# A change to a kernel

A Trainium2 kernel in raw Bass. Each change is traced through the code before it is run; then its result is given, and at the end why.

## The inputs

The reference program's inputs, by name, type and shape:

~~~text
x: float32 [16, 128, 256]
ctx_1024: float32 [16, 128, 256]
fside_BxSxS2_0: float32 [16, 128, 128]
L0_attn_W_in: float32 [1024, 256]
L0_attn_conv_w: float32 [512, 4]
L0_attn_conv_b: float32 [512]
L0_attn_W_xproj: float32 [544, 512]
L0_attn_D: float32 [512]
L0_attn_W_out: float32 [256, 512]
L0_xattn_Wk: float32 [16, 16]
L0_xattn_Wq: float32 [16, 16]
L0_xattn_Wv: float32 [16, 16]
L0_ffn_gate_w: float32 [256, 32]
L0_ffn_gate_b: float32 [32]
L0_ffn_w1: float32 [32, 256, 1024]
L0_ffn_b1: float32 [32, 1024]
L0_ffn_w2: float32 [32, 1024, 256]
L0_ffn_b2: float32 [32, 256]
L1_attn_Wq: float32 [256, 256]
L1_attn_Wk: float32 [256, 256]
L1_attn_Wv: float32 [256, 256]
L1_attn_Wo: float32 [256, 256]
L1_attn_bo: float32 [256]
L1_xattn_Wq: float32 [256, 256]
L1_xattn_bq: float32 [256]
L1_xattn_Wk: float32 [256, 256]
L1_xattn_bk: float32 [256]
L1_xattn_Wv: float32 [256, 256]
L1_xattn_bv: float32 [256]
L1_xattn_beta_risk: float32 []
L1_xattn_beta_prio: float32 []
L1_xattn_beta_impl: float32 []
L1_ffn_ln1_w: float32 [256]
L1_ffn_ln2_w: float32 [256]
L1_ffn_wqkv: float32 [384, 256]
L1_ffn_wo: float32 [256, 256]
L1_ffn_gate_w: float32 [8, 256]
L1_ffn_w13: float32 [8, 1024, 256]
L1_ffn_w2: float32 [8, 256, 512]
~~~

## The kernel

This version passes the check below. Parts that the changes do not touch are left out, as marked.

~~~python
from contextlib import ExitStack
import numpy as np
import concourse.bass as bass
from concourse import mybir
F32 = mybir.dt.float32
BF16 = mybir.dt.bfloat16
I32 = mybir.dt.int32
U32 = mybir.dt.uint32
ALU = mybir.AluOpType
ACT = mybir.ActivationFunctionType
AX = mybir.AxisListType.X
P = 128
NSEQ = 16
D = 256
KD = D // P
NTH = 2
GS = 2
GT = GS * P
RS = NTH * GS
RT = RS * P
NROUND = NSEQ // RS
NBANK = 8 // NTH
NU = 8
NH, HD = 16, 16
DI = 512
KI = DI // P
DSTATE = 16
E0, F0 = 32, 1024
CAP = 154
E1, F1 = 8, 512
R1 = NSEQ * P + P
NT1 = NSEQ * P * 2 // P + E1
NEG = -1.0e30
LN_EXP = "natural_log_exp_and_others"
POLY = [-0.037, 0.481, -2.3, 4.917, -1.791]
RING = 4
NB = 8
ND = 8
DCONST = [(0, 8), (8, 24), (24, 88), (88, 88 + NT1), (88 + NT1, 88 + 2 * NT1)]
STOP = None
LAG_C, LAG_A1, LAG_A2 = 1, 0, 1
LAG_U = 2
class Lane:
    def __init__(self, eng, sem, step=1):
        self.eng, self.sem, self.step, self.count, self.seen = eng, sem, step, 0, {}
    def mark(self, ins):
        self.count += self.step
        ins.then_inc(self.sem, self.step)
        return (self, self.count)
    def need(self, *marks):
        for m in marks:
            if m is not None and self.seen.get(m[0], 0) < m[1]:
                self.eng.wait_ge(m[0].sem, m[1])
                self.seen[m[0]] = m[1]
class Core:
    def __init__(self, nc, ctx):
        self.nc, self.ctx = nc, ctx
        self.pe = Lane(nc.tensor, self.sem("pe"))
        self.dve = Lane(nc.vector, self.sem("dve"))
        self.act = Lane(nc.scalar, self.sem("act"))
        self.pool = Lane(nc.gpsimd, self.sem("pool"))
        self.sp = Lane(nc.sync, self.sem("sp"))
        self.lanes = [self.pe, self.dve, self.act, self.pool, self.sp]
        self.streams = []
        self.ps = ctx.enter_context(nc.psum_tensor("ps", [P, 8, 512], F32))
        self.bank_read = [None] * 8
    def sem(self, name):
        return self.ctx.enter_context(self.nc.semaphore("s_" + name))
    def stream(self, name, reset=True):
        s = Lane(None, self.sem(name), 16)
        if reset:
            self.streams.append(s)
        return s
    def new_epoch(self):
        for lane in self.lanes:
            lane.need((lane, lane.count))
        for s in self.streams:
            self.sp.need((s, s.count))
        self.nc.all_engine_barrier()
        for x in self.lanes + self.streams:
            if x.count:
                self.nc.sync.sem_clear(x.sem)
            x.count = 0
        for x in self.lanes:
            x.seen = {}
        self.bank_read = [None] * 8
        self.nc.all_engine_barrier()
    def transposes(self, bank, pairs, ident, *marks):
        self.pe.need(self.bank_read[bank], *marks)
        for col, src in pairs:
            n = src.shape[0]
            ins = self.nc.tensor.transpose(self.ps[0:src.shape[1], bank, col:col + n], src, ident[0:n, 0:n])
        return self.pe.mark(ins)
    def products(self, bank, parts, *marks):
        self.pe.need(self.bank_read[bank], *marks)
        for col, w, x in parts:
            for k in range(len(w)):
                out = self.ps[0:w[k].shape[-1], bank, col:col + x[k].shape[-1]]
                ins = self.nc.tensor.matmul(out, w[k], x[k], start=(k == 0), stop=(k == len(w) - 1), skip_group_check=True)
        return self.pe.mark(ins)
def alternate(threads, lag=0):
    for _ in alternately(threads, lag):
        pass
def alternately(threads, lag=0):
    threads, turn = list(threads), 0
    starts = {t: lag * n for n, t in enumerate(threads)}
    while threads:
        turn += 1
        for t in [t for t in threads if turn > starts[t]]:
            try:
                next(t)
            except StopIteration:
                threads.remove(t)
        yield
class Thread:
    def __init__(self, n, nc, ctx, prefix):
        self.n, self.nc, self.ctx, self.prefix = n, nc, ctx, prefix
        self.copy = ""
        self.banks = [NBANK * n + b for b in range(NBANK)]
        self.seqs = slice(GS * n, GS * n + GS)
        self.tok = slice(GT * n, GT * n + GT)
    def sb(self, name, shape, dt=F32, ctx=None):
        name = self.prefix + name + str(self.n) + self.copy
        return (ctx or self.ctx).enter_context(self.nc.sbuf_tensor(name, shape, dt))
    def common(self):
        self.xg = self.sb("xg", [P, GS, D])
        self.xn = self.sb("xn", [P, GS, D])
        self.xt = self.sb("xt", [P, KD, GT])
        self.st, self.mv = self.sb("st", [P, GS, 6]), self.sb("mv", [P, GS, 2])
        self.ve, self.rs, self.r2, self.ss = (self.sb(x, [P, GS]) for x in ("ve", "rs", "r2", "ss"))
        self.ao = self.sb("ao", [P, GS, D])
    def for_attention(self, ctx, spare=None):
        sb = lambda name, shape: self.sb(name, shape, F32, ctx)
        self.qt, self.kp = sb("qt", [P, KD, GT]), sb("kp", [P, KD, 4, GT])
        self.vv = sb("vv", [P, GS, NH, 32])
        self.units = [Unit(ch, self, sb, spare) for ch in range(KD)]
class Unit:
    def __init__(self, ch, t, sb, spare):
        self.ch, self.t, self.banks = ch, t, t.banks[2 * ch:2 * ch + 2]
        name = lambda x: x + "ab"[ch]
        big = lambda x: next(spare) if spare and ch else sb(name(x), [P, NU, P])
        self.d, self.pt = big("d"), big("pt")
        self.os = sb(name("os"), [P, 2 * P])
        self.mx, self.rz = sb(name("mx"), [P, NU]), sb(name("rz"), [P, NU])
        if spare:
            self.ee, self.ll = big("ee"), self.pt
            self.zz, self.en, self.po, self.gt = (sb(name(x), [P, NU]) for x in ("zz", "en", "po", "gt"))
def layernorm(c, t, con, x_ready, xn_free=None, want_t=True, out=None):
    nc, dve = c.nc, c.dve
    out = t.xn if out is None else out
    dve.need(x_ready, xn_free)
    for s in range(GS):
# ... lines 153 to 183 left out
def transpose_rows(c, t, con, x, ready, scale=None):
# ... lines 185 to 188 left out
    if scale is None:
        m = act.mark(nc.scalar.activation(t.xt[:, :, :], c.ps[:, b, :], ACT.Copy))
    else:
        for k in range(KD):
            m = act.mark(nc.scalar.activation(t.xt[:, k, :], c.ps[:, b, GT * k:GT * k + GT], ACT.Copy, scale=scale[:, k:k + 1]))
    c.bank_read[b] = m
    yield
    return m
def by_channel(c, bank, w, x, ready):
    return c.products(bank, [(GT * ch, [w[:, k, P * ch:P * ch + P] for k in range(KD)], [x[:, k, :] for k in range(KD)])
                             for ch in range(KD)], *ready)
def by_token(c, bank, w, x, ready):
    n = w.shape[-1]
    return c.products(bank, [(n * s, [x[:, k, P * s:P * s + P] for k in range(w.shape[1])], [w[:, k, :] for k in range(w.shape[1])])
                             for s in range(GS)], *ready)
def head_keys(c, kp, src, par, mark):
    nc, act = c.nc, c.act
    act.need(mark)
    for j in range(4):
        m = act.mark(nc.scalar.activation(kp[:, :, j, :], src.rearrange("p (c t) -> p c t", c=KD), ACT.Copy, scale=par[:, j:j + 1]))
    return m
def attention(c, t, con, make_v, ready, mask=None, temperature=None):
    nc, pe, dve, act = c.nc, c.pe, c.dve, c.act
    def unit(u, s, v_ok):
# ... lines 213 to 216 left out
        if mask is not None:
            for b in (b0, b1):
                nc.tensor.matmul(c.ps[:, b, :], con["ident_bf"], mask, start=True, stop=True, skip_group_check=True)
        for b in range(2):
            ins = nc.tensor.matmul(c.ps[:, b0 + b, :], t.qt[64 * b:64 * b + 64, ch, tok],
                                   t.kp[64 * b:64 * b + 64, ch, :, tok], start=(mask is None), stop=True,
                                   tile_position=(64 * b, 0), skip_group_check=True)
# ... lines 224 to 229 left out
        c.bank_read[b0] = c.bank_read[b1] = m
# ... lines 231 to 238 left out
        act.need(tr)
        m = act.mark(nc.scalar.activation(u.pt[:, :, :], both, ACT.Copy))
        c.bank_read[b0] = c.bank_read[b1] = m
        yield
        pe.need(m, v_ok, c.bank_read[b0])
        for n in range(NU):
            r, at = n % 4, n // 4
            ins = nc.tensor.matmul(c.ps[32 * r:32 * r + 32, b0, P * at:P * at + P], t.vv[:, s, NU * ch + n, :],
                                   u.pt[:, n, :], start=True, stop=True, tile_position=(0, 32 * r), skip_group_check=True)
        m = pe.mark(ins)
        act.need(m)
        m = act.mark(nc.scalar.activation(u.os[:, :], c.ps[:, b0, 0:2 * P], ACT.Copy))
        c.bank_read[b0] = m
        yield
        m = c.transposes(b1, [(P * at, u.os[:, P * at:P * at + P]) for at in range(2)], con["ident"], m)
        ot = c.ps[:, b1, 0:2 * P].rearrange("p (h e) -> p h e", e=32)
        dve.need(m)
# ... lines 256 to 259 left out
        c.bank_read[b1] = u.done = m
        yield
    v_ok = [make_v(s) for s in range(GS)]
    yield
    def half(u):
        for s in range(GS):
            yield from unit(u, s, v_ok[s])
    yield from alternately((half(u) for u in t.units), LAG_U)
    return max((u.done for u in t.units), key=lambda m: m[1])
class Router:
    def __init__(self, c, ctx, con, prefix, n_exp):
        def sb(name, shape, dt=F32):
            return ctx.enter_context(c.nc.sbuf_tensor(prefix + name, shape, dt))
        self.c, self.con, self.n_exp = c, con, n_exp
        self.lg = sb("lg", [P, RS, n_exp])
        self.m8, self.i8 = sb("m8", [P, RS, 8]), sb("i8", [P, RS, 8], U32)
        self.gap, self.den = sb("gap", [P, RS]), sb("den", [P, RS])
        self.idx, self.w, self.pos = sb("idx", [P, RS, 2]), sb("w", [P, RS, 2]), sb("pos", [P, RS, 2])
        self.oh, self.pr = sb("oh", [P, RS, 2, n_exp]), sb("pr", [P, RS, 2, n_exp])
        self.ohs = sb("ohs", [P, RS, n_exp], BF16)
# ... lines 280 to 317 left out
        by = c.ps[:, b, 0:RS * n_exp].rearrange("p (s e) -> p s e", e=n_exp)
        for k in range(2):
            m = dve.mark(nc.vector.tensor_tensor(self.pr[:, :, k, :], self.oh[:, :, k, :], by, ALU.mult))
        c.bank_read[b] = m
# ... lines 322 to 327 left out
def phase_a(c, con, dram, persist, s_zero, load_ahead):
    nc, pe, dve, act, pool, sp = c.nc, c.pe, c.dve, c.act, c.pool, c.sp
    with ExitStack() as ctx:
        def sb(name, shape, dt=F32):
            return ctx.enter_context(nc.sbuf_tensor("a_" + name, shape, dt))
# ... lines 333 to 343 left out
        slot, gidx = sb("slot", [P, RS, 2], U32), sb("gidx", [P, RS, 2], U32)
        gwt = sb("gwt", [P, RS, 2])
        router = Router(c, ctx, con, "a_", E0)
        threads = [Thread(n, nc, ctx, "a_") for n in range(NTH)]
        for t in threads:
            t.common()
            t.rows = t.sb("rows", [P, GS, D])
# ... lines 351 to 360 left out
        x_all = persist["x"]
        s_ct, s_disp = c.stream("a_ct"), c.stream("a_disp", reset=False)
        def dispatch():
            for s in range(RS):
                for k in range(2):
                    s_disp.mark(nc.gpsimd.indirect_dma_start(
                        out=dram["xe"], out_offset=bass.IndirectOffsetOnAxis(ap=slot[:, s, k:k + 1], axis=0),
                        in_=threads[s // GS].rows[:, s % GS, :], in_offset=None, bounds_check=E0 * CAP - 1, oob_is_err=False))
        def gated_block(t, x_in):
            ba, bb, bc_, bd_ = t.banks
            _, xt_ok = yield from layernorm(c, t, con, x_in)
# ... lines 372 to 440 left out
            return a
        def cross_attention(t, x_in, ct_in):
            ba, bb, bc_, bd_ = t.banks
            ctt = ct[:, :, t.tok]
# ... lines 445 to 456 left out
            def make_v(s):
                r = c.products(bd_, [(P * ch, [ctt[:, ch, P * s:P * s + P]], [bd[:, 2, :]]) for ch in range(KD)], ct_in)
                act.need(r, vz)
                a = act.mark(nc.scalar.activation(t.vv[:, s, :, 0:HD], c.ps[:, bd_, 0:D].rearrange("p (h e) -> p h e", e=HD), ACT.Copy))
                c.bank_read[bd_] = a
                return a
# ... lines 463 to 465 left out
        def routing(rnd):
# ... lines 467 to 474 left out
            dve.mark(nc.vector.tensor_copy(persist["gidx"][:, bass.ds(rnd * RS, RS), :], sidx[:, :, :]))
            nc.gpsimd.wait_ge(s_zero.sem, s_zero.count)
            pool.need(a)
            dispatch()
            a = dve.mark(nc.vector.tensor_scalar(over[:, :, :], over[:, :, :], -1.0, 1.0, ALU.mult, ALU.add))
            dve.need(a, w)
            dve.mark(nc.vector.tensor_tensor(persist["gwt"][:, bass.ds(rnd * RS, RS), :], router.w[:, :, :], over[:, :, :], ALU.mult))
        def a_round(rnd, before=None):
# ... lines 483 to 486 left out
                def block(t):
                    t.copy = "_first" if before is None else ""
                    t.xb = t.sb("xb", [P, KI, GS, P + 3], F32, inner)
                    t.xc, t.sz, t.t1 = (t.sb(name, [P, KI, GT], F32, inner) for name in ("xc", "sz", "t1"))
                    t.cs, t.bc = t.sb("cs", [DSTATE, GT], F32, inner), t.sb("bc", [DSTATE, GT], F32, inner)
                    t.pad = pool.mark(nc.gpsimd.memset(t.xb[:, :, :, 0:3], 0.0))
                    m = act.mark(nc.scalar.activation(t.xg[:, :, :], x_all[:, bass.ds(rnd * RS + GS * t.n, GS), :], ACT.Copy))
                    ready[t.n] = yield from gated_block(t, m)
# ... lines 495 to 499 left out
            with ExitStack() as inner:
                def cross(t):
# ... lines 502 to 507 left out
                    if before is not None:
                        nc.vector.wait_ge(s_disp.sem, (before + 1) * (16 * 2 * RS))
                    _, xt_ok = yield from layernorm(c, t, con, x, out=t.rows)
                    b = t.banks[1]
# ... lines 512 to 523 left out
def v_constants(c, t):
    c.pool.mark(c.nc.gpsimd.memset(t.vv[:, :, :, HD + 1:32], 0.0))
    return c.pool.mark(c.nc.gpsimd.memset(t.vv[:, :, :, HD:HD + 1], 1.0))
def phase_b(c, con, dram, ring, s_ring):
    nc, pe, dve, act, pool, sp = c.nc, c.pe, c.dve, c.act, c.pool, c.sp
    w1r, w2r = ring
    MF = F0 // P
    TAIL = CAP - P
    with ExitStack() as ctx:
        def sb(name, shape, dt=F32):
            return ctx.enter_context(nc.sbuf_tensor("b_" + name, shape, dt))
# ... lines 535 to 546 left out
        s_x, s_y = c.stream("b_x", reset=False), [c.stream("b_y0"), c.stream("b_y1")]
# ... lines 548 to 552 left out
        def load_rows(first):
            s_x.mark(nc.sync.dma_start(xe[:, :, :], xe_rows[0:P, bass.ds(first, NB), :]))
            s_x.mark(nc.sync.dma_start(xe2[:, :, :], xe_rows[P:CAP, bass.ds(first, NB), :]))
        def experts(first, it, refill):
            nc.tensor.wait_ge(s_x.sem, (it + 1) * 32)
            b_in = act.mark(nc.scalar.activation(b1l[:, :, :], b1[:, bass.ds(first, NB), :], ACT.Copy))
            b_in = act.mark(nc.scalar.activation(b2l[:, :, :], b2[:, bass.ds(first, NB), :], ACT.Copy))
# ... lines 560 to 564 left out
            def turn_in(e):
                pe.need(c.bank_read[4])
                for k in range(KD):
                    nc.tensor.transpose(c.ps[:, 4, CAP * k:CAP * k + P], xe[:, e, k:D:KD], con["ident"])
                    t = nc.tensor.transpose(c.ps[:, 4, CAP * k + P:CAP * k + CAP], xe2[:, e, k:D:KD], con["ident"][0:TAIL, 0:TAIL])
                t = pe.mark(t)
                if e == NB - 1 and refill == NB:
                    sp.need(t)
                    load_rows(first + NB)
                dve.need(t, xt_read[e - 2] if e >= 2 else None)
                xt_ok[e] = dve.mark(nc.vector.tensor_copy(xet[:, e % 2, :, :], c.ps[:, 4, 0:KD * CAP].rearrange("p (k t) -> p k t", k=KD)))
                c.bank_read[4] = xt_ok[e]
            def up(e):
                slot = e % RING
                pe.need(xt_ok[e])
                nc.tensor.wait_ge(s_ring[slot].sem, it * (32 * NB // RING) + 32 * (e // RING + 1))
                act.need(down_ok[e - 2] if e >= 2 else None)
                for m in range(MF):
                    b = (m // 2) % 4
                    if m % 2 == 0:
                        pe.need(c.bank_read[b])
                    for k in range(KD):
                        ins = nc.tensor.matmul(c.ps[:, b, CAP * (m % 2):CAP * (m % 2) + CAP], w1r[:, slot, k, m:F0:MF],
                                               xet[:, e % 2, k, :], start=(k == 0), stop=(k == KD - 1), skip_group_check=True)
                    if m % 2 == 1:
                        r = pe.mark(ins)
                        act.need(r)
                        for q in (m - 1, m):
                            a = act.mark(nc.scalar.activation(ht[:, e % 2, q, :], c.ps[:, b, CAP * (q % 2):CAP * (q % 2) + CAP],
                                                              ACT.Gelu, bias=b1l[:, e, q:q + 1]))
                        c.bank_read[b] = a
                xt_read[e] = r
                h_ok[e] = a
            def down(e):
                slot = e % RING
                pe.need(h_ok[e], c.bank_read[5])
                for j in range(KD):
                    for m in range(MF):
                        ins = nc.tensor.matmul(c.ps[:, 5, CAP * j:CAP * j + CAP], w2r[:, slot, m, P * j:P * j + P],
                                               ht[:, e % 2, m, :], start=(m == 0), stop=(m == MF - 1), skip_group_check=True)
                down_ok[e] = pe.mark(ins)
                dve.need(down_ok[e], turned[e - 2] if e >= 2 else None)
                for j in range(KD):
                    a = dve.mark(nc.vector.tensor_scalar(yt[:, e % 2, j, :], c.ps[:, 5, CAP * j:CAP * j + CAP], b2l[:, e, j:j + 1], None, ALU.add))
                c.bank_read[5] = a
                yt_ok[e] = a
                if e < refill:
                    sp.need(down_ok[e])
                    load_expert(c, dram, ring, s_ring, slot, first + e + RING)
# ... lines 614 to 642 left out
def load_expert(c, dram, ring, s_ring, slot, e):
    nc = c.nc
    s_ring[slot].mark(nc.sync.dma_start(ring[0][:, slot:slot + 1, :, :].rearrange("p e k f -> p e (k f)"),
                                        dram["w1"].rearrange("e (p k) f -> p e (k f)", p=P)[:, bass.ds(e, 1), :]))
    s_ring[slot].mark(nc.sync.dma_start(ring[1][:, slot:slot + 1, :, :].rearrange("p e m d -> p e (m d)"),
                                        dram["w2"].rearrange("e (p m) d -> p e (m d)", p=P)[:, bass.ds(e, 1), :]))
class Gathers:
    def __init__(self, c, sb, persist, table, name):
        self.c, self.persist, self.table = c, persist, table
        self.idx = sb(name + "_gi", [P, RS, 2], U32)
        self.rows = sb(name + "_g", [P, RS, 2, D])
        self.stream = c.stream(name + "_gather", reset=False)
    def fetch(self, rnd, *free):
        c, nc = self.c, self.c.nc
        c.dve.need(*free)
        m = c.dve.mark(nc.vector.tensor_copy(self.idx[:, :, :], self.persist["gidx"][:, bass.ds(rnd * RS, RS), :]))
        c.pool.need(m, *free)
        for s in range(RS):
            for k in range(2):
                self.stream.mark(nc.gpsimd.indirect_dma_start(
                    out=self.rows[:, s, k, :], out_offset=None, in_=self.table,
                    in_offset=bass.IndirectOffsetOnAxis(ap=self.idx[:, s, k:k + 1], axis=0)))
    def wait(self, lane, rounds):
        lane.eng.wait_ge(self.stream.sem, rounds * (16 * 2 * RS))
def rms_rows(c, t, x, out, ready, free=None):
    nc, dve, act = c.nc, c.dve, c.act
# ... lines 669 to 679 left out
def phase_c(c, con, dram, persist, spare):
    nc, pe, dve, act, pool, sp = c.nc, c.pe, c.dve, c.act, c.pool, c.sp
    with ExitStack() as ctx:
        def sb(name, shape, dt=F32):
            return ctx.enter_context(nc.sbuf_tensor("c_" + name, shape, dt))
# ... lines 685 to 690 left out
        rows = sb("rows", [P, 2, D])
# ... lines 692 to 696 left out
        gwl = sb("gwl", [P, RS, 2])
# ... lines 698 to 700 left out
        gath = Gathers(c, sb, persist, dram["ye"], "c")
        threads = [Thread(n, nc, ctx, "c_") for n in range(NTH)]
        for t in threads:
            t.common()
            t.rows = t.sb("rows", [P, GS, D])
# ... lines 706 to 724 left out
        x_all = persist["x"]
        s_ct, s_disp = c.stream("c_ct"), c.stream("c_disp", reset=False)
        def dispatch():
            for s in range(RS):
                for k in range(2):
                    s_disp.mark(nc.gpsimd.indirect_dma_start(
                        out=dram["xd"], out_offset=bass.IndirectOffsetOnAxis(ap=slot[:, s, k:k + 1], axis=0),
                        in_=threads[s // GS].rows[:, s % GS, :], in_offset=None))
        def values(t, w, x_ok, copy):
            b = t.banks[3]
            def make_v(s):
                r = c.products(b, [(0, [t.xt[:, k, P * s:P * s + P] for k in range(KD)], [w[:, k, :] for k in range(KD)])], x_ok)
                act.need(r)
                a = act.mark(copy(s, b))
                c.bank_read[b] = a
                return a
            return make_v
        def temperature():
# ... lines 743 to 778 left out
            return exponents
        def causal_attention(t, x_in):
            ba, bb, bc_, bd_ = t.banks
            _, xt_ok = yield from layernorm(c, t, con, x_in)
# ... lines 783 to 793 left out
            done = yield from attention(c, t, con, make_v, (q_ok, k_ok), mask=con["mask"], temperature=temperature())
            xt_ok = yield from transpose_rows(c, t, con, t.ao, done)
            r = by_token(c, bb, wa[:, 3, :, :], t.xt, (xt_ok,))
            yield
            flat = t.xg[:, :, :].rearrange("p s d -> p (s d)")
# ... lines 799 to 801 left out
            dve.need(a)
            return dve.mark(nc.vector.tensor_tensor(t.xg[:, :, :], t.xg[:, :, :], rows[:, 0:1, :].to_broadcast([P, GS, D]), ALU.add))
        def cross_attention(t, x_in, ct_in):
            ba, bb, bc_, bd_ = t.banks
            ctt = ct[:, :, t.tok]
# ... lines 807 to 813 left out
            v_ok = dve.mark(nc.vector.tensor_tensor(t.ao[:, :, :], c.ps[:, bd_, :].rearrange("p (s d) -> p s d", s=GS),
                                                    rows[:, 1:2, :].to_broadcast([P, GS, D]), ALU.add))
            c.bank_read[bd_] = v_ok
            _, xt_ok = yield from layernorm(c, t, con, x_in)
            r = by_channel(c, bb, wc[:, 0, :, :], t.xt, (xt_ok,))
            yield
            dve.need(r)
# ... lines 821 to 841 left out
            act.need(r)
            p_ok = act.mark(nc.scalar.activation(t.units[0].pt[:, 0:GS, :].rearrange("p h k -> p (h k)"), c.ps[:, ba, 0:GT], ACT.Copy))
            c.bank_read[ba] = p_ok
            dve.need(z)
# ... lines 846 to 854 left out
            return a
        def rotary_attention(t, x_in):
            ba, bb, bc_, bd_ = t.banks
            u_ok, _ = yield from layernorm(c, t, con, x_in, want_t=False)
            h_ok = yield from rms_rows(c, t, t.xn, t.ao, u_ok, (pe, pe.count))
            xt_ok = yield from transpose_rows(c, t, con, t.ao, h_ok, scale=cols[:, 2, :])
            keys = t.units[0].ee[:, 0:2 * GS, :]
            for what, dst in ((0, t.qt[:, :, :].rearrange("p c (s l) -> p (c s) l", l=P)), (1, keys)):
                r0 = by_channel(c, bb, wf[:, 2 * what, :, :], t.xt, (xt_ok,))
                r1 = by_channel(c, bc_, wf[:, 2 * what + 1, :, :], t.xt, (xt_ok,))
                yield
                tmp = t.units[0].ll[:, 0:2 * GS, :]
# ... lines 867 to 880 left out
            yield
            make_v = values(t, wv, xt_ok, lambda v, b: nc.scalar.activation(
                t.vv[:, v, :, 0:HD].rearrange("p (g r) e -> p g r e", r=4),
                c.ps[:, b, 0:4 * HD].rearrange("p (g e) -> p g e", e=HD)[:, :, None, :].to_broadcast([P, 4, 4, HD]), ACT.Copy))
            done = yield from attention(c, t, con, make_v, (q_ok, k_ok), mask=con["mask"])
            xt_ok = yield from transpose_rows(c, t, con, t.ao, done)
            r = by_token(c, bb, wf[:, 4, :, :], t.xt, (xt_ok,))
            yield
            flat = t.xn[:, :, :].rearrange("p s d -> p (s d)")
# ... lines 890 to 893 left out
        def routing(rnd):
            pos, w = yield from router.run(total)
            dve.need(pos, w)
            a = dve.mark(nc.vector.scalar_tensor_tensor(out=slot[:, :, :], in0=router.idx[:, :, :], scalar=float(R1), in1=router.pos[:, :, :], op0=ALU.mult, op1=ALU.add))
            pool.need(a)
            dispatch()
            for name, part in (("choice", router.idx), ("place", router.pos), ("gwt", router.w)):
                dve.mark(nc.vector.tensor_copy(persist[name][:, bass.ds(rnd * RS, RS), :], part[:, :, :]))
        def c_round(rnd, before=None):
            nc.scalar.preload_act_table_set(LN_EXP)
            ct_in = s_ct.mark(nc.sync.dma_start(ct[:, :, :], dram["ctx_t"][:, :, bass.ds(rnd * RT, RT)]))
            ct_in = s_ct.mark(nc.sync.dma_start(phi[:, :, :], dram["phi"][:, bass.ds(rnd * RS, RS), :]))
            gw_in = act.mark(nc.scalar.activation(gwl[:, :, :], persist["gwt"][:, bass.ds(rnd * RS, RS), :], ACT.Copy))
            gath.wait(dve, rnd + 1)
            read = [None] * NTH
            def layer(t):
                a = act.mark(nc.scalar.activation(t.xg[:, :, :], x_all[:, bass.ds(rnd * RS + GS * t.n, GS), :], ACT.Copy))
                dve.need(gw_in, a)
                for k in range(2):
                    for s in range(GS):
                        a = dve.mark(nc.vector.scalar_tensor_tensor(out=t.xg[:, s, :], in0=gath.rows[:, GS * t.n + s, k, :], scalar=gwl[:, GS * t.n + s, k:k + 1],
                                                                    in1=t.xg[:, s, :], op0=ALU.mult, op1=ALU.add))
                    dve.need(a)
# ... lines 917 to 924 left out
                act.need(x)
                act.mark(nc.scalar.activation(x_all[:, bass.ds(rnd * RS + GS * t.n, GS), :], t.xg[:, :, :], ACT.Copy))
                if STOP is None:
                    if before is not None:
                        nc.vector.wait_ge(s_disp.sem, (before + 1) * (16 * 2 * RS))
                        dve_seen = dve.mark(nc.vector.tensor_copy(t.mv[:, 0, 0:1], t.mv[:, 0, 0:1]))
                        act.need(dve_seen)
                    h_ok = yield from rms_rows(c, t, t.xn, t.rows, u, (pe, pe.count))
                    xt_ok = yield from transpose_rows(c, t, con, t.rows, h_ok, scale=cols[:, 3, :])
                    b = t.banks[1]
                    r = by_token(c, b, gw, t.xt, (xt_ok,))
                    dve.need(r)
                    c.bank_read[b] = dve.mark(nc.vector.tensor_copy(router.lg[:, t.seqs, :], c.ps[:, b, 0:GS * E1].rearrange("p (s e) -> p s e", e=E1)))
            def between():
                if before is not None:
                    yield from routing(before)
                while None in read:
                    yield
                gath.fetch(rnd + 1, *read)
            alternate([layer(t) for t in threads] + [between()], LAG_C)
            c.new_epoch()
        c_round(0)
        with nc.Fori(0, NROUND - 1) as i:
            c_round(i + 1, before=i)
        alternate([routing(NROUND - 1)])
        pool.need((s_disp, NROUND * 16 * 2 * RS))
        gath.wait(dve, NROUND + 1)
        c.new_epoch()
def phase_d(c, con, dram, persist, w13, w_ready, out):
    nc, pe, dve, act, pool, sp = c.nc, c.pe, c.dve, c.act, c.pool, c.sp
    MF = F1 // P
    with ExitStack() as ctx:
        def sb(name, shape, dt=F32):
            return ctx.enter_context(nc.sbuf_tensor("d_" + name, shape, dt))
        w2 = sb("w2", [P, E1 * F1 // P, D])
        dconst = sb("dconst", [P, dram["dconst"].shape[1]])
        cols = sb("cols", [P, 4, KD])
        cnt = sb("cnt", [P, E1])
        tail = sb("tail", [P, E1], U32)
        cmp = sb("cmp", [P, NT1, 16])
        til = sb("til", [P, E1])
        end = sb("end", [P, E1])
        ej = sb("ej", [P, NT1])
        sj = sb("sj", [P, NT1])
        look = sb("look", [P, 2 * NSEQ, E1])
        base = sb("base", [P, 2 * NSEQ])
        row = sb("row", [P, NT1], I32)
        wex = sb("wex", [P, NT1], I32)
        xd = sb("xd", [P, ND, D])
        xt = sb("xt", [P, 2, KD, P])
        gs = sb("gs", [P, 2, F1])
        g = sb("g", [P, 2, F1])
        gt = sb("gt", [P, 2, MF, P])
        yd = sb("yd", [P, ND, D])
        k_tail, k_tile, k_upto, k_j, k_jrow = (dconst[:, a:b] for a, b in DCONST)
        s_c = c.stream("d_c")
        s_c.mark(nc.sync.dma_start(dconst[:, :], dram["dconst"]))
        m = s_c.mark(nc.sync.dma_start(cols[:, :, :], dram["cols"]))
        w2_in = c.stream("d_w2").mark(nc.sync.dma_start(w2[:, :, :], dram["w2d"]))
        pe.need(c.bank_read[0])
        r = pe.mark(nc.tensor.matmul(c.ps[:, 0, 0:E1], con["ones_bf"], persist["total"][:, :], start=True, stop=True))
        dve.need(r, m)
        a = dve.mark(nc.vector.tensor_copy(cnt[:, :], c.ps[:, 0, 0:E1]))
        dve.need(a)
        tl = dve.mark(nc.vector.tensor_tensor(tail[:, :], cnt[:, :], k_tail, ALU.add))
        pool.need(tl)
        s_tail = c.stream("d_tail", reset=False)
        for e in range(E1):
            t_in = s_tail.mark(nc.gpsimd.indirect_dma_start(
                out=dram["xd"], out_offset=bass.IndirectOffsetOnAxis(ap=tail[:, e:e + 1], axis=0),
                in_=con["zero"][:, 0:D], in_offset=None))
        pool.need(t_in)
        cv = cmp[:, 0:E1, :]
        a = dve.mark(nc.vector.tensor_tensor(cv, cnt[:, :, None].to_broadcast([P, E1, 16]), k_tile[:, None, :].to_broadcast([P, E1, 16]), ALU.is_gt))
# ... lines 999 to 1001 left out
        cv = cmp[:, 0:E1, 0:E1]
        a = dve.mark(nc.vector.tensor_tensor(cv, til[:, None, :].to_broadcast([P, E1, E1]), k_upto.rearrange("p (a b) -> p a b", a=E1), ALU.mult))
        dve.need(a)
        a = dve.mark(nc.vector.tensor_reduce(end[:, :], cv, AX, ALU.add))
        dve.need(a)
        flat = lambda t: t[:, :, :].rearrange("p s k -> p (s k)")
        dve.need(a)
        a = dve.mark(nc.vector.tensor_tensor(look[:, :, :], flat(persist["choice"])[:, :, None].to_broadcast([P, 2 * NSEQ, E1]),
                                             con["iota"][:, None, 0:E1].to_broadcast([P, 2 * NSEQ, E1]), ALU.is_equal))
        a = dve.mark(nc.vector.tensor_tensor(ej[:, 0:E1], end[:, :], til[:, :], ALU.subtract))
        dve.need(a)
        a = dve.mark(nc.vector.tensor_tensor(look[:, :, :], look[:, :, :], ej[:, None, 0:E1].to_broadcast([P, 2 * NSEQ, E1]), ALU.mult))
        dve.need(a)
        a = dve.mark(nc.vector.tensor_reduce(base[:, :], look[:, :, :], AX, ALU.add))
        dve.need(a)
        a = dve.mark(nc.vector.scalar_tensor_tensor(out=flat(persist["gidx"])[:, 0:2 * NSEQ], in0=base[:, :], scalar=float(P),
                                                    in1=flat(persist["place"]), op0=ALU.mult, op1=ALU.add))
        cv = cmp[:, :, 0:E1]
        a = dve.mark(nc.vector.tensor_tensor(cv, end[:, None, :].to_broadcast([P, NT1, E1]), k_j[:, :, None].to_broadcast([P, NT1, E1]), ALU.is_le))
        dve.need(a)
        a = dve.mark(nc.vector.tensor_reduce(ej[:, :], cv, AX, ALU.add))
        a = dve.mark(nc.vector.tensor_tensor(cv, cv, til[:, None, :].to_broadcast([P, NT1, E1]), ALU.mult))
        dve.need(a)
        a = dve.mark(nc.vector.tensor_reduce(sj[:, :], cv, AX, ALU.add))
        dve.need(a)
        a = dve.mark(nc.vector.scalar_tensor_tensor(out=sj[:, :], in0=sj[:, :], scalar=-float(P), in1=k_jrow, op0=ALU.mult, op1=ALU.add))
        dve.need(a)
        a = dve.mark(nc.vector.scalar_tensor_tensor(out=row[:, :], in0=ej[:, :], scalar=float(R1), in1=sj[:, :], op0=ALU.mult, op1=ALU.add))
        a = dve.mark(nc.vector.tensor_scalar(wex[:, :], ej[:, :], float(E1 - 1), None, ALU.min))
        pe.need(w_ready, w2_in)
        c.new_epoch()
        s_x, s_y = c.stream("d_x"), c.stream("d_y")
        with nc.Fori(0, NT1 // ND) as i:
            at = [sp.eng.value_load(row[0:1, bass.ds(i * ND + n, 1)], min_val=0, max_val=E1 * R1 + 7 * P) for n in range(ND)]
            x_in = [s_x.mark(nc.sync.dma_start(xd[:, n, :], dram["xd"][bass.ds(at[n], P), :])) for n in range(ND)]
            x_in = [x_in[-1]] * ND
            xt_ok, up_ok, g_ok, gt_ok, dn_ok, gt_tr = ([None] * ND for _ in range(6))
            def turn_in(n):
                b = 6
                pe.need(x_in[n], c.bank_read[b])
                for k in range(KD):
                    t = nc.tensor.transpose(c.ps[:, b, P * k:P * k + P], xd[:, n, P * k:P * k + P], con["ident"])
                t = pe.mark(t)
                act.need(t, up_ok[n - 2] if n >= 2 else None)
                for k in range(KD):
                    a = act.mark(nc.scalar.activation(xt[:, n % 2, k, :], c.ps[:, b, P * k:P * k + P], ACT.Copy, scale=cols[:, 3, k:k + 1]))
                c.bank_read[b] = a
                xt_ok[n] = a
            def up(n):
                e = pe.eng.value_load(wex[0:1, bass.ds(i * ND + n, 1)], min_val=0, max_val=E1 - 1)
                for half in range(2):
                    b = 2 * (n % 2) + half
                    pe.need(xt_ok[n], c.bank_read[b])
                    for k in range(KD):
                        ins = nc.tensor.matmul(c.ps[:, b, :], xt[:, n % 2, k, :], w13[:, bass.ds(e * (2 * KD) + 2 * k + half, 1), :],
                                               start=(k == 0), stop=(k == KD - 1))
                    r = pe.mark(ins)
                    if half == 0:
                        act.need(r)
                        a = act.mark(nc.scalar.activation(gs[:, n % 2, :], c.ps[:, b, :], ACT.Silu))
                        c.bank_read[b] = a
                    else:
                        dve.need(r, a, gt_tr[n - 2] if n >= 2 else None)
                        g_ok[n] = dve.mark(nc.vector.tensor_tensor(g[:, n % 2, :], gs[:, n % 2, :], c.ps[:, b, :], ALU.mult))
                        c.bank_read[b] = g_ok[n]
                up_ok[n] = r
                return e
            def turn_hidden(n):
                t = c.transposes(4, [(P * m, g[:, n % 2, P * m:P * m + P]) for m in range(MF)], con["ident"], g_ok[n])
                gt_tr[n] = t
                dve.need(t, dn_ok[n - 2] if n >= 2 else None)
                gt_ok[n] = dve.mark(nc.vector.tensor_copy(gt[:, n % 2, :, :].rearrange("p m t -> p (m t)"), c.ps[:, 4, :]))
                c.bank_read[4] = gt_ok[n]
            def down(n, e):
                pe.need(gt_ok[n], c.bank_read[5])
                for m in range(MF):
                    ins = nc.tensor.matmul(c.ps[:, 5, 0:D], gt[:, n % 2, m, :], w2[:, bass.ds(e * MF + m, 1), :], start=(m == 0), stop=(m == MF - 1))
                dn_ok[n] = pe.mark(ins)
                dve.need(dn_ok[n])
                a = dve.mark(nc.vector.tensor_copy(yd[:, n, :], c.ps[:, 5, 0:D]))
                c.bank_read[5] = a
                sp.need(a)
                s_y.mark(nc.sync.dma_start(dram["yd"][bass.ds((i * ND + n) * P, P), :], yd[:, n, :]))
            es = [None] * ND
            turn_in(0)
            es[0] = up(0)
            turn_in(1)
            for n in range(ND):
                if n + 1 < ND:
                    es[n + 1] = up(n + 1)
                turn_hidden(n)
                if n + 2 < ND:
                    turn_in(n + 2)
                down(n, es[n])
            c.new_epoch()
        gath = Gathers(c, sb, persist, dram["yd"], "d")
        xo = sb("xo", [P, RS, D])
        gwl = sb("gwl", [P, RS, 2])
        s_o = c.stream("out")
        gath.fetch(0)
        c.new_epoch()
        with nc.Fori(0, NROUND) as i:
            a = act.mark(nc.scalar.activation(gwl[:, :, :], persist["gwt"][:, bass.ds(i * RS, RS), :], ACT.Copy))
            a = act.mark(nc.scalar.activation(xo[:, :, :], persist["x"][:, bass.ds(i * RS, RS), :], ACT.Copy))
            dve.need(a)
            gath.wait(dve, i + 1)
            for k in range(2):
                for s in range(RS):
                    a = dve.mark(nc.vector.scalar_tensor_tensor(out=xo[:, s, :], in0=gath.rows[:, s, k, :], scalar=gwl[:, s, k:k + 1],
                                                                in1=xo[:, s, :], op0=ALU.mult, op1=ALU.add))
                dve.need(a)
            gath.fetch(i + 1, a)
            sp.need(a)
            s_o.mark(nc.sync.dma_start(out.rearrange("s l d -> l s d")[:, bass.ds(i * RS, RS), :], xo[:, :, :]))
            c.new_epoch()
        gath.wait(dve, NROUND + 1)
def build(nc, dram, out, stop=STOP):
    for name, n in (("xe", E0 * CAP), ("ye", E0 * CAP), ("xd", E1 * R1 + E1 * P), ("yd", NT1 * P)):
        dram[name] = nc.dram_tensor(name, (n, D), F32, kind="Internal").ap()
    with ExitStack() as ctx:
        c = Core(nc, ctx)
        dve, pool, pe, act = c.dve, c.pool, c.pe, c.act
        def sb(name, shape, dt=F32):
            return ctx.enter_context(nc.sbuf_tensor(name, shape, dt))
        cf = sb("cf", [P, dram["cf"].shape[1]])
        cb = sb("cb", [P, dram["cb"].shape[1]], BF16)
        persist = {"x": sb("x_all", [P, NSEQ, D]), "gidx": sb("gidx_all", [P, NSEQ + RS, 2], U32),
                   "gwt": sb("gwt_all", [P, NSEQ, 2]), "total": sb("total1", [P, E1], BF16), "choice": sb("choice", [P, NSEQ, 2]),
                   "place": sb("place", [P, NSEQ, 2])}
        con = {"ident": cf[:, 0:128], "par": cf[:, 128:132], "iota": cf[:, 132:164], "mhalf": cf[:, 164:164 + GS],
               "ones": cf[:, 168:296], "rope": cf[:, 296:808].rearrange("p (n l) -> p n l", l=P), "ident_bf": cb[:, 0:128], "mask": cb[:, 128:640],
               "before_bf": cb[:, 640:768], "ones_bf": cb[:, 768:896]}
        zero = sb("zero", [P, D])
        s_in = c.stream("in")
        with nc.sbuf_tensor("cb_f32", list(dram["cb"].shape), F32) as cb_f32:
            s_in.mark(nc.sync.dma_start(cf[:, :], dram["cf"]))
            m = s_in.mark(nc.sync.dma_start(cb_f32[:, :], dram["cb"]))
            dve.need(m)
            c.sp.need(dve.mark(nc.vector.tensor_copy(cb[:, :], cb_f32[:, :])))
        m = s_in.mark(nc.sync.dma_start(persist["x"][:, :, :], dram["x"]))
        for lane in (pe, dve, act, pool):
            lane.need(m)
        zm = dve.mark(nc.vector.memset(zero[:, :], 0.0))
        act.need(zm)
        s_zero = c.stream("zero", reset=False)
        zp = max(n for n in range(1, P + 1) if E0 * CAP % n == 0)
        s_zero.mark(nc.scalar.dma_start(dram["xe"].rearrange("(p n) d -> p n d", p=zp),
                                        zero[0:zp, None, :].to_broadcast([zp, E0 * CAP // zp, D])))
        xd_tail = dram["xd"][E1 * R1:, :].rearrange("(p r) d -> p (r d)", p=P)
        s_zero.mark(nc.scalar.dma_start(xd_tail.rearrange("p (n e) -> p n e", e=D), zero[:, None, :].to_broadcast([P, E1, D])))
        con["zero"] = zero
        gz = dve.mark(nc.vector.memset(persist["gidx"][:, NSEQ:, :], 0))
        with ExitStack() as stack:
            ring = (stack.enter_context(nc.sbuf_tensor("ring1", [P, RING, KD, F0], F32)),
                    stack.enter_context(nc.sbuf_tensor("ring2", [P, RING, F0 // P, D], F32)))
            s_ring = [c.stream("ring%d" % n, reset=False) for n in range(RING)]
            phase_a(c, con, dram, persist, s_zero, lambda: [load_expert(c, dram, ring, s_ring, n, n) for n in range(RING)])
            if stop != "a":
                phase_b(c, con, dram, ring, s_ring)
        if stop != "a":
            with ExitStack() as stack:
                w13 = stack.enter_context(nc.sbuf_tensor("w13", [P, E1 * KD * 2, F1], F32))
                s_w = c.stream("w_d", reset=False)
                split = 5 * KD * 2
                s_w.mark(nc.sync.dma_start(w13[:, 0:split, :], dram["w13"][:, 0:split, :]))
                spare = iter([w13[:, r:r + 2, :].rearrange("p r (h k) -> p (r h) k", k=P) for r in range(split, E1 * KD * 2, 2)])
                phase_c(c, con, dram, persist, spare)
                w_ready = s_w.mark(nc.sync.dma_start(w13[:, split:, :], dram["w13"][:, split:, :]))
                if stop is None:
                    phase_d(c, con, dram, persist, w13, w_ready, out)
        if stop is not None:
            s = c.stream("o")
            c.sp.need(s.mark(nc.sync.dma_start(out.rearrange("s l d -> l s d"), persist["x"][:, :, :])))
def constants():
    p = np.arange(P)
    par = np.stack([(p // HD) % 4 == j for j in range(4)], 1).astype(np.float32)
    cf = np.concatenate([np.eye(P), par, np.tile(np.arange(E0), (P, 1)), np.full((P, 4), -0.5),
# ... lines 1179 to 1181 left out
    ang = np.tile(np.concatenate([ang, ang], 1).T, (P // HD, 1))
    sign = np.where(p % HD < HD // 2, -1.0, 1.0)[:, None]
    cos, sin = np.cos(ang), np.sin(ang) * sign
    cf = np.concatenate([cf, cos * HD ** -0.5, sin * HD ** -0.5, cos, sin], 1).astype(np.float32)
    e8, j = np.arange(E1), np.arange(NT1)
    dconst = np.concatenate([p[:, None] + R1 * e8[None, :]] + [np.tile(v.reshape(1, -1), (P, 1)) for v in (
        P * np.arange(16), e8[None, :] <= e8[:, None], j, P * j)], 1).astype(np.float32)
    causal = np.where(p[None, :] > p[:, None], NEG, 0.0)
    cb = np.concatenate([np.eye(P), np.tile(causal, (1, 4)), (p[:, None] < p[None, :]).astype(np.float32), np.ones((P, P))], 1).astype(np.float32)
    return {"cf": cf, "cb": cb, "dconst": dconst}
def layouts(x):
    def chunks(w):
        return np.ascontiguousarray(w.reshape(-1, P, w.shape[1]).transpose(1, 0, 2))
    a = {}
    a["x"] = np.ascontiguousarray(x["x"].transpose(1, 0, 2))
    a["ctx_t"] = chunks(x["ctx_1024"].reshape(NSEQ * P, D).T)
    a["win"] = chunks(x["L0_attn_W_in"].T)
    w = x["L0_attn_W_xproj"].T
# ... lines 1200 to 1204 left out
    bd = np.zeros((P, 3, P), np.float32)
    for n, name in enumerate(("L0_xattn_Wq", "L0_xattn_Wk", "L0_xattn_Wv")):
        for h in range(P // HD):
            bd[HD * h:HD * h + HD, n, HD * h:HD * h + HD] = x[name].T
# ... lines 1209 to 1220 left out
    kv = HD * (NH // 4)
    k = np.repeat(qkv[D:D + kv].reshape(4, HD, D), 4, axis=0).reshape(D, D)
    a["wf"] = stack([q.T, q[swap].T, k.T, k[swap].T, x["L1_ffn_wo"].T])
    a["wv"] = chunks(qkv[D + kv:].T)
# ... lines 1225 to 1227 left out
    a["bo"], a["bv"] = x["L1_attn_bo"], x["L1_xattn_bv"]
    for n, name in enumerate(("risk", "prio", "impl")):
        a["beta%d" % n] = np.asarray(x["L1_xattn_beta_" + name]).reshape(1)
    a["phi"] = np.ascontiguousarray(x["fside_BxSxS2_0"].transpose(1, 0, 2))
# ... lines 1232 to 1236 left out
def kernel(**inputs):
    import concourse.bacc as bacc
    from concourse.bass_utils import run_bass_kernel_spmd
    nc = bacc.Bacc("TRN2", target_bir_lowering=False, num_devices=1)
    arrays = {"in_" + k: v for k, v in {**layouts({k: np.asarray(v) for k, v in inputs.items()}), **constants()}.items()}
    dram = {k[3:]: nc.dram_tensor(k, v.shape, mybir.dt.from_np(v.dtype), kind="ExternalInput").ap() for k, v in arrays.items()}
    out = nc.dram_tensor("out_dram", (NSEQ, P, D), F32, kind="ExternalOutput").ap()
    build(nc, dram, out)
    r = run_bass_kernel_spmd(nc, [arrays], core_ids=[0])
    return r.results[0]["out_dram"]
~~~

## The check

Each version is built for the chip and then run in the instruction-level simulator with its race detector on. The run must end, and the outputs must be finite and agree with the reference within bounds. A version can fail by a data race, a semaphore race, a deadlock, NaN or inf, wrong values, a read of memory that it has not written, or a refusal by the build. The simulator fills memory that was never written with NaN and refuses most reads of bytes that still belong to an earlier tile.

## Change 1, to the kernel above

~~~diff
--- before.py
+++ after.py
@@ -40,6 +40,7 @@
 STOP = None
 LAG_C, LAG_A1, LAG_A2 = 1, 0, 1
 LAG_U = 2
+RLAG = 0
 class Lane:
     def __init__(self, eng, sem, step=1):
         self.eng, self.sem, self.step, self.count, self.seen = eng, sem, step, 0, {}
@@ -103,7 +104,7 @@
         pass
 def alternately(threads, lag=0):
     threads, turn = list(threads), 0
-    starts = {t: lag * n for n, t in enumerate(threads)}
+    starts = {t: lag * n if n < NTH else RLAG for n, t in enumerate(threads)}
     while threads:
         turn += 1
         for t in [t for t in threads if turn > starts[t]]:
@@ -968,7 +969,7 @@
         sj = sb("sj", [P, NT1])
         look = sb("look", [P, 2 * NSEQ, E1])
         base = sb("base", [P, 2 * NSEQ])
-        row = sb("row", [P, NT1], I32)
+        row = sb("row", [P, NT1 + ND], I32)
         wex = sb("wex", [P, NT1], I32)
         xd = sb("xd", [P, ND, D])
         xt = sb("xt", [P, 2, KD, P])
@@ -1026,30 +1027,38 @@
         dve.need(a)
         a = dve.mark(nc.vector.scalar_tensor_tensor(out=sj[:, :], in0=sj[:, :], scalar=-float(P), in1=k_jrow, op0=ALU.mult, op1=ALU.add))
         dve.need(a)
-        a = dve.mark(nc.vector.scalar_tensor_tensor(out=row[:, :], in0=ej[:, :], scalar=float(R1), in1=sj[:, :], op0=ALU.mult, op1=ALU.add))
+        dve.mark(nc.vector.memset(row[:, NT1:], 0))
+        row_ok = dve.mark(nc.vector.scalar_tensor_tensor(out=row[:, 0:NT1], in0=ej[:, :], scalar=float(R1), in1=sj[:, :], op0=ALU.mult, op1=ALU.add))
         a = dve.mark(nc.vector.tensor_scalar(wex[:, :], ej[:, :], float(E1 - 1), None, ALU.min))
+        s_x, s_y = c.stream("d_x", reset=False), c.stream("d_y")
+        def load_tile(j, n):
+            at = sp.eng.value_load(row[0:1, bass.ds(j, 1)], min_val=0, max_val=E1 * R1 + 7 * P)
+            s_x.mark(nc.sync.dma_start(xd[:, n, :], dram["xd"][bass.ds(at, P), :]))
+        sp.need(row_ok, t_in)
+        for n in range(ND):
+            load_tile(n, n)
         pe.need(w_ready, w2_in)
         c.new_epoch()
-        s_x, s_y = c.stream("d_x"), c.stream("d_y")
         with nc.Fori(0, NT1 // ND) as i:
-            at = [sp.eng.value_load(row[0:1, bass.ds(i * ND + n, 1)], min_val=0, max_val=E1 * R1 + 7 * P) for n in range(ND)]
-            x_in = [s_x.mark(nc.sync.dma_start(xd[:, n, :], dram["xd"][bass.ds(at[n], P), :])) for n in range(ND)]
-            x_in = [x_in[-1]] * ND
-            xt_ok, up_ok, g_ok, gt_ok, dn_ok, gt_tr = ([None] * ND for _ in range(6))
+            nc.tensor.wait_ge(s_x.sem, (i + 1) * (16 * ND))
+            xt_ok, up_ok, gs_ok, g_ok, gt_ok, dn_ok, gt_tr = ([None] * ND for _ in range(7))
             def turn_in(n):
                 b = 6
-                pe.need(x_in[n], c.bank_read[b])
+                pe.need(c.bank_read[b])
                 for k in range(KD):
                     t = nc.tensor.transpose(c.ps[:, b, P * k:P * k + P], xd[:, n, P * k:P * k + P], con["ident"])
                 t = pe.mark(t)
+                sp.need(t)
+                load_tile((i + 1) * ND + n, n)
                 act.need(t, up_ok[n - 2] if n >= 2 else None)
                 for k in range(KD):
                     a = act.mark(nc.scalar.activation(xt[:, n % 2, k, :], c.ps[:, b, P * k:P * k + P], ACT.Copy, scale=cols[:, 3, k:k + 1]))
                 c.bank_read[b] = a
                 xt_ok[n] = a
-            def up(n):
-                e = pe.eng.value_load(wex[0:1, bass.ds(i * ND + n, 1)], min_val=0, max_val=E1 - 1)
-                for half in range(2):
+            def expert(n):
+                return pe.eng.value_load(wex[0:1, bass.ds(i * ND + n, 1)], min_val=0, max_val=E1 - 1)
+            def up(n, e, halves=range(2)):
+                for half in halves:
                     b = 2 * (n % 2) + half
                     pe.need(xt_ok[n], c.bank_read[b])
                     for k in range(KD):
@@ -1058,14 +1067,13 @@
                     r = pe.mark(ins)
                     if half == 0:
                         act.need(r)
-                        a = act.mark(nc.scalar.activation(gs[:, n % 2, :], c.ps[:, b, :], ACT.Silu))
-                        c.bank_read[b] = a
+                        gs_ok[n] = act.mark(nc.scalar.activation(gs[:, n % 2, :], c.ps[:, b, :], ACT.Silu))
+                        c.bank_read[b] = gs_ok[n]
                     else:
-                        dve.need(r, a, gt_tr[n - 2] if n >= 2 else None)
+                        dve.need(r, gs_ok[n], gt_tr[n - 2] if n >= 2 else None)
                         g_ok[n] = dve.mark(nc.vector.tensor_tensor(g[:, n % 2, :], gs[:, n % 2, :], c.ps[:, b, :], ALU.mult))
                         c.bank_read[b] = g_ok[n]
                 up_ok[n] = r
-                return e
             def turn_hidden(n):
                 t = c.transposes(4, [(P * m, g[:, n % 2, P * m:P * m + P]) for m in range(MF)], con["ident"], g_ok[n])
                 gt_tr[n] = t
@@ -1084,37 +1092,39 @@
                 s_y.mark(nc.sync.dma_start(dram["yd"][bass.ds((i * ND + n) * P, P), :], yd[:, n, :]))
             es = [None] * ND
             turn_in(0)
-            es[0] = up(0)
+            es[0] = expert(0)
+            up(0, es[0])
             turn_in(1)
             for n in range(ND):
                 if n + 1 < ND:
-                    es[n + 1] = up(n + 1)
+                    es[n + 1] = expert(n + 1)
+                    up(n + 1, es[n + 1], (0,))
                 turn_hidden(n)
+                if n + 1 < ND:
+                    up(n + 1, es[n + 1], (1,))
                 if n + 2 < ND:
                     turn_in(n + 2)
                 down(n, es[n])
             c.new_epoch()
-        gath = Gathers(c, sb, persist, dram["yd"], "d")
-        xo = sb("xo", [P, RS, D])
-        gwl = sb("gwl", [P, RS, 2])
-        s_o = c.stream("out")
-        gath.fetch(0)
+        rows = sb("rows", [P, 2 * NSEQ, D])
+        x_all = persist["x"]
+        s_g, s_o = c.stream("d_gather"), c.stream("out")
+        for j in range(2 * NSEQ):
+            m = s_g.mark(nc.gpsimd.indirect_dma_start(out=rows[:, j, :], out_offset=None, in_=dram["yd"],
+                                                      in_offset=bass.IndirectOffsetOnAxis(ap=persist["gidx"][:, j // 2, j % 2:j % 2 + 1], axis=0)))
+            if j % 4 == 3:
+                s = j // 2 - 1
+                dve.need(m)
+                for k in range(2):
+                    for q in (s, s + 1):
+                        a = dve.mark(nc.vector.scalar_tensor_tensor(out=x_all[:, q, :], in0=rows[:, 2 * q + k, :], scalar=persist["gwt"][:, q, k:k + 1],
+                                                                    in1=x_all[:, q, :], op0=ALU.mult, op1=ALU.add))
+                    dve.need(a)
+                sp.need(a)
+                s_o.mark(nc.sync.dma_start(out.rearrange("s l d -> l s d")[:, s:s + 2, :], x_all[:, s:s + 2, :]))
+        sp.need((s_o, s_o.count))
+        sp.need((s_x, (NT1 // ND + 1) * 16 * ND))
         c.new_epoch()
-        with nc.Fori(0, NROUND) as i:
-            a = act.mark(nc.scalar.activation(gwl[:, :, :], persist["gwt"][:, bass.ds(i * RS, RS), :], ACT.Copy))
-            a = act.mark(nc.scalar.activation(xo[:, :, :], persist["x"][:, bass.ds(i * RS, RS), :], ACT.Copy))
-            dve.need(a)
-            gath.wait(dve, i + 1)
-            for k in range(2):
-                for s in range(RS):
-                    a = dve.mark(nc.vector.scalar_tensor_tensor(out=xo[:, s, :], in0=gath.rows[:, s, k, :], scalar=gwl[:, s, k:k + 1],
-                                                                in1=xo[:, s, :], op0=ALU.mult, op1=ALU.add))
-                dve.need(a)
-            gath.fetch(i + 1, a)
-            sp.need(a)
-            s_o.mark(nc.sync.dma_start(out.rearrange("s l d -> l s d")[:, bass.ds(i * RS, RS), :], xo[:, :, :]))
-            c.new_epoch()
-        gath.wait(dve, NROUND + 1)
 def build(nc, dram, out, stop=STOP):
     for name, n in (("xe", E0 * CAP), ("ye", E0 * CAP), ("xd", E1 * R1 + E1 * P), ("yd", NT1 * P)):
         dram[name] = nc.dram_tensor(name, (n, D), F32, kind="Internal").ap()
~~~

### Trace

1. The hunks, in order.
 - `RLAG = 0` is new. `alternately` starts any thread with index >= NTH at RLAG instead of `lag * n`. This touches emission order in phase C.
 - `row` grows from [P, 40] to [P, 48]; the tail `row[:, NT1:]` is set to 0.
 - `s_x` becomes `reset=False` and moves before the epoch. `load_tile` and eight loads ahead of the loop are new. The loop waits on PE with `(i + 1) * (16 * ND)`, and `turn_in` refills `xd[:, n, :]`.
 - `up` is split into `expert` and halves, with `gs_ok` as a list. This touches banks 0-3, gs, g and xt.
 - The schedule places `turn_hidden(n)` (bank 4) between the two halves of `up(n + 1)`.
 - The output loop is replaced by 32 unrolled gathers into `rows` [P, 32, 256] on one stream `s_g`. The adds go into `x_all`, the stores use `s_o`, and two closing SP waits are added.

2. RLAG. `c_round` passes two `layer` threads and `between()`, with LAG_C = 1. The starts were 0, 1, 2 and are now 0, 1, 0. Could a wait come before its producer? `layer` emits `nc.vector.wait_ge(s_disp.sem, ...)` late, and `routing(before)` must be emitted on DVE before that wait. An earlier start moves it the safe way. The router's PSUM bank and its yields are in left-out lines (`run`), as are the phase A call lines, so nothing further can be read there. `attention` passes two units, indices 0 and 1, so its starts do not change.

3. The row table. NT1 = 2048*2/128 + 8 = 40, and the loop makes 40/8 = 5 trips.
 - Ahead of the loop the indices are 0..7. Trip 0 refills 8..15, trip 2 refills 24..31, and trip 4 refills 40..47. The highest index is 47, inside 48.
 - Indices 40..47 hold 0 from the memset, so those loads fetch DRAM rows 0..127. Expert 0's rows plus its 128 zero tail rows cover that range even at a count of zero.
 - `sp.need(row_ok, t_in)` orders the first value loads after the table write and after all eight tail scatters, since `t_in` is the full 128 of `s_tail`. Phase C's scatters were waited by `pool.need((s_disp, ...))` followed by an epoch.

4. `s_x` counts. Eight loads give 128. Trip 0 waits for 128, and its refills are issued only after `sp.need(t)`, where `t` is a PE mark behind that wait. After trip 0 the total is 256 and trip 1 waits for 256. Trip 4 waits for 640 and then issues eight more, and the end waits for (5+1)*128 = 768. Each PE wait asks for the whole total issued so far, and the refills it does not count are issued only after it, so no later increment can stand in. The stream is not in `c.streams`, so no epoch clears it with loads in flight. The wait is closed.

5. Overwriting xd. The transposes of `xd[:, n, :]` finish before `t`, and `sp.need(t)` precedes the refill. `xd` is not touched by another engine. The first eight loads land in phase D's own buffer after phase C's closing epoch.

6. The split `up`. Emission on PE for n = 0 is: half 0 of up(1) (bank 2), transposes of g[0] (bank 4), half 1 of up(1) (bank 3), turn_in(2) (bank 6), down(0) (bank 5).
 - Is gs[0] overwritten by tile 2 before DVE has read it for tile 0? `up(2, ..., (0,))` follows `turn_hidden(0)` on PE, which waited for `g_ok[0]`. ACT needs that matmul's mark, so the Silu comes after the multiply.
 - g[1] for tile 3 waits for `gt_tr[1]`.
 - xt[0] for tile 2 waits for `up_ok[0]`, which both halves have set by then. For tile 3, `up_ok[1]` is half 1's mark, because half 1 is emitted before turn_in(3).
 - On DVE the order is now gt copy(0), multiply(1), yd copy(0). The gt copy waits for transposes needing `g_ok[0]`, which was emitted earlier. No cycle appears.
 - `es[n]` is loaded on PE as before and is used by the halves and by `down`.

7. Space. w13 takes 64 KiB, w2 32, x_all 16, the new rows 32, xd and yd 16, gs, g, gt and xt about 14, and the rest near 10. That is about 184 KiB of roughly 208, so it fits.

8. Final gathers, indices. At j = 3, s = 0 and the adds read rows[2q + k] for q = 0, 1, which are rows 0..3. At j = 31, s = 14 and they read rows 28..31. The k = 0 adds are followed by `dve.need(a)` before k = 1 rereads the same x_all slots, and the store waits for the last mark. Every `yd` store was waited by the loop's `new_epoch`. The indices in `persist["gidx"]` were written before an epoch. Values and addresses are right.

9. Final gathers, semaphore. The producer is `m = s_g.mark(nc.gpsimd.indirect_dma_start(...))`, issued 32 times with no pool wait between. The consumer, at j % 4 == 3, is `dve.need(m)`. The first wait is for 64, the middle one at j = 15 for 256, the last for 512.
 Can the first wait be met by anything other than gathers 0..3? Nothing makes Pool wait for DVE before it issues gathers 4, 5, 6 and on, so up to 32 gathers are in flight on one semaphore. The Trainium skill, on why a DMA increments its semaphore by 16, says each of the 16 engines posts its own +1 as its share lands. It also says that with two DMAs in flight on one semaphore, a later one's early completions can fill the count and the wait passes before the earlier one has fully landed. Here engine 0 may have finished gather 4 while engine 15 still owes gather 3. The count then reaches 64 with part of rows[3] not landed.
 Does queue order rescue it? The same skill text on DMA ordering says nothing orders DMAs across the 16 engines. The suspicion stands for the waits at 64, 128, ..., 448. Only the last wait, for 512, asks for the whole total.

10. The neighbouring code as contrast. The removed Gathers use had `gath.wait(dve, i + 1)` for a complete round of 8 gathers, and `gath.fetch(i + 1, a)` made Pool wait for the DVE result before issuing more. The removed `x_in = [x_in[-1]] * ND` likewise replaced partial waits by the total. In `build`, the wait for 32 on `s_in` is followed by `c.sp.need(...)` before the next DMA on that stream. The change drops that discipline for `s_g` alone. `s_o` is waited only at its full count, by `sp.need((s_o, s_o.count))`.

11. Weighing. The prefetch, the split halves, the space and the indices hold. The hidden router lines under the new lag stay a small unknown. The first fault expected is the DVE wait for 64 on `s_g`, which increments of later, unordered gathers can meet; that holds by structure on every schedule. The unlanded rows it could expose are a data race as a consequence, but the wait itself is what is ambiguous. The forecast is a semaphore race in the final gathers.

Verdict before the run: it fails with a semaphore race (chance of passing: 14 in 100).

### Result

The version failed with a semaphore race.

~~~text
SemaphoreRace: DVE (I-8606) waits for semaphore $128 s_d_gather >= 64, which can be met by Pool (I-8595) (incremented it to 16), Pool (I-8598) (incremented it to 32), Pool (I-8601) (incremented it to 48), Pool (I-8604) (incremented it to 64) and also by Pool (I-8664) (incremented it to 240), Pool (I-8667) (incremented it to 256), Pool (I-8679) (incremented it to 272), Pool (I-8682) (incremented it to 288): on hardware the wait may pass after either.
~~~

## Trying a fix

Step 9 found it: the DVE wait for 64 on `s_d_gather` counts gathers 0 to 3, and the message adds Pool increments to 240 through 288, from j = 14 to 17. Each four-gather group needs its own semaphore; Pool waits would give up the in-flight gathers.

~~~diff
--- before.py
+++ after.py
@@ -1109,7 +1109,7 @@
         rows = sb("rows", [P, 2 * NSEQ, D])
         x_all = persist["x"]
-        s_g, s_o = c.stream("d_gather"), c.stream("out")
+        s_g, s_o = [c.stream("d_gather%d" % n) for n in range(NSEQ // 2)], c.stream("out")
         for j in range(2 * NSEQ):
-            m = s_g.mark(nc.gpsimd.indirect_dma_start(out=rows[:, j, :], out_offset=None, in_=dram["yd"],
+            m = s_g[j // 4].mark(nc.gpsimd.indirect_dma_start(out=rows[:, j, :], out_offset=None, in_=dram["yd"],
                                                       in_offset=bass.IndirectOffsetOnAxis(ap=persist["gidx"][:, j // 2, j % 2:j % 2 + 1], axis=0)))
             if j % 4 == 3:
~~~

Each of the eight streams receives four gathers, and its only DVE wait asks for all 64 increments, so no later gather can stand in. The closing epoch waits for every stream before clearing it. Seven more semaphores are needed, within the 256 on the core, of which some are reserved, if numbering continues near 128. A later fault in the output values or in the `xd` prefetch could still have been hidden, but the printed waits for those are for full totals. Chance of passing: 88 in 100.

The patched version passed the check.

The run confirms that one stream per group of four gathers closes the race; the patched version was not run on a chip. The patch cures the fault: each DVE wait now asks for all that its semaphore ever receives. It adds no order between the gathers, so Pool can still issue all 32 without waiting for DVE, and it gives up no part of the change, at the price of seven more semaphores.

## Why change 1 failed

A wait for at least a count of DMA increments is safe only against increments ordered after that wait, or after the increments that it counts. The Trainium skill, on why a DMA increments its semaphore by 16, gives the ground: a gather's engines finish independently, and a wait on a semaphore that two DMAs in flight shared was seen on trn2 to let stale bytes be read. Before the change, `gath.wait` asked for whole rounds and `gath.fetch(i + 1, a)` held Pool until DVE had read them.

A chip would be harmed too: DVE could read parts of `rows` that have not landed.

The trace in hindsight. The forecast was right, and step 9 decided it. Its example used gather 4; the message names gathers later in the loop, by the same mechanism. The patched version keeps the prefetch on `s_x`, the split `up` and the new start lag, so the check accepts what steps 2 to 8 let stand; that settles nothing about the chip. Step 2 rested partly on left-out lines of `run` and the phase A calls, and said so. The trace named a stale read of `rows` as a consequence; with a full wait per group, the patched version does not have it.

To carry over. When a wait asks for less than all that its semaphore will receive, check that each increment it does not count is ordered after the wait, or after the increments that it counts. It is not enough that the wait equals what the code has issued up to that line: here `dve.need(m)` at j = 3 asks for exactly the four gathers issued above it, and nothing held back the later ones.
